# A change to a kernel

A Trainium2 kernel in raw Bass. Each change is traced through the code before it is run; then its result is given, and at the end why.

## The inputs

The reference program's inputs, by name, type and shape:

~~~text
x: float32 [16, 100, 256]
ctx_768: float32 [16, 361, 192]
L0_xattn_Wq: float32 [256, 256]
L0_xattn_bq: float32 [256]
L0_xattn_Wk: float32 [192, 256]
L0_xattn_bk: float32 [256]
L0_xattn_Wv: float32 [192, 256]
L0_xattn_bv: float32 [256]
L0_xattn_Wo: float32 [256, 256]
L0_xattn_bo: float32 [256]
L0_ffn_router_w: float32 [256, 8]
L0_ffn_w1: float32 [8, 256, 1024]
L0_ffn_b1: float32 [8, 1024]
L0_ffn_w2: float32 [8, 1024, 256]
L0_ffn_b2: float32 [8, 256]
L0_ffn_sw1: float32 [256, 1024]
L0_ffn_sb1: float32 [1024]
L0_ffn_sw2: float32 [1024, 256]
L0_ffn_sb2: float32 [256]
L1_xattn_W_d2v: float32 [256, 192]
L1_xattn_b_d2v: float32 [256]
L1_xattn_W_img: float32 [256, 256]
L1_xattn_b_img: float32 [256]
L1_xattn_W_txt: float32 [256, 256]
L1_xattn_b_txt: float32 [256]
L1_xattn_W_att0: float32 [128, 256]
L1_xattn_b_att0: float32 [128]
L1_xattn_W_att1: float32 [128, 256]
L1_xattn_b_att1: float32 [128]
L1_xattn_W_f1: float32 [1024, 512]
L1_xattn_b_f1: float32 [1024]
L1_xattn_W_f2: float32 [256, 1024]
L1_xattn_b_f2: float32 [256]
L1_ffn_wf: float32 [256, 256]
L1_ffn_uf: float32 [256, 256]
L1_ffn_bf: float32 [256]
L1_ffn_wi: float32 [256, 256]
L1_ffn_ui: float32 [256, 256]
L1_ffn_bi: float32 [256]
L1_ffn_wc: float32 [256, 256]
L1_ffn_uc: float32 [256, 256]
L1_ffn_bc: float32 [256]
L1_ffn_wo: float32 [256, 256]
L1_ffn_uo: float32 [256, 256]
L1_ffn_bo: float32 [256]
L1_ffn_in_c: float32 [256]
~~~

## The kernel

This version passes the check below. Parts that the changes do not touch are left out, as marked.

~~~python
from contextlib import ExitStack
import concourse.bass as bass
from concourse import mybir
F32 = mybir.dt.float32
BF16 = mybir.dt.bfloat16
F16 = mybir.dt.float16
I32 = mybir.dt.int32
ALU = mybir.AluOpType
ACT = mybir.ActivationFunctionType
AX = mybir.AxisListType
RMAX = bass.bass_isa.ReduceOp.max
STAGE = 4
B, T, C = 16, 100, 256
NTOK = B * T
KV, CK = 361, 192
CC = C // 128
# ... lines 17 to 21 left out
E, FF = 8, 1024
CAP = -(-2 * 5 * NTOK // (4 * E))
CT = CAP // 4
FC = FF // 128
# ... lines 26 to 28 left out
def wait(eng, sem, value):
    if isinstance(value, int) and value <= 0:
        return
    eng.wait_ge(sem, value)
def build(nc, a, out):
    ctx = ExitStack()
    with ctx:
# ... lines 36 to 39 left out
        bank = [ctx.enter_context(nc.psum_tensor(f"bank{n}", [128, 512], F32)) for n in range(8)]
        x = sb("x", [T, B, C])
        xn = sb("xn", [T, B, C])
        xnT = sb("xnT", [128, CC, NTOK])
# ... lines 44 to 70 left out
        oscale = sb("oscale", [128, 8])
# ... lines 72 to 75 left out
        WEIGHTS = [("d2v", KC, 2, C), ("img", 128, CC, C), ("txt", 128, CC, C), ("att0", 128, CC, 128),
                   ("att1", 128, CC, 128), ("f1", 128, 4, FF), ("f2", 128, FC, C)]
        D2V, IMG, TXT, ATT, F1, F2 = 0, 1, 2, 3, 5, 6
        w_q = [sb(f"wq_{name}", [rows_, k, n], BF16) for name, rows_, k, n in WEIGHTS]
# ... lines 80 to 91 left out
        def ln_vector(v, k):
# ... lines 93 to 101 left out
            v.tensor_scalar(vareps[:, :], meanvar[:, :, 1], LN_EPS, None, ALU.add).then_inc(ln_var, 1)
# ... lines 103 to 105 left out
            for b in range(B):
                v.tensor_scalar(xn[:, b, :], x[:, b, :], meanvar[:, b, 0:1], rstd[:, b:b + 1],
                                ALU.subtract, ALU.mult).then_inc(ln_xn, 1)
# ... lines 109 to 141 left out
        NG, GT = 4, NTOK // 4
        NB = NG + E
        xs_d = nc.dram_tensor("slots_in", (E * CAP + 2 * NTOK, C), F32, kind="Internal").ap()
# ... lines 145 to 147 left out
        sw2 = sbb("sw2", [128, FC, C])
# ... lines 149 to 208 left out
        def split_weight(v, name):
            raw, (hi, lo) = w_in_[name]
            vs.inc(v.tensor_scalar(hi[:, :, :], raw[:, :, :], WS, None, ALU.mult))
            vs.sync(v)
            v.scalar_tensor_tensor(lo[:, :, :], raw[:, :, :], WS, hi[:, :, :], ALU.mult, ALU.subtract).then_inc(w_sp, 1)
# ... lines 214 to 226 left out
        def k_scalar(s, b, p, c):
            s.wait_ge(k_mm, 2 * b + c + 1)
            wait(s, k_l, 2 * b + c - 1)
            s.activation(k32[c][:, :], UB_[:, 0:KV], ACT.Identity, scale=1.0 / WS, bias=bk_col[:, c:c + 1]
                         ).then_inc(k_32, 1)
        def k_vector(v, b, p, c):
            v.wait_ge(k_32, 2 * b + c + 1)
            wait(v, k_out, 32 * b)
# ... lines 235 to 238 left out
        def q_tensor(pe, b, p):
            wait(pe, m_t, 2 * b - 1)
            for c in range(CC):
                n = 0
                for k in range(CC):
                    for i, j in TERMS:
                        src = xh if j == 0 else xl
                        mm = pe.matmul(UB_[:, c * T:(c + 1) * T], wq[i][:, k, c * 128:(c + 1) * 128],
                                       src[:, k, bass.ds(b * T, T)], start=(c == 0 and n == 0), stop=(n == 5),
                                       skip_group_check=True)
                        n += 1
            mm.then_inc(q_mm, 1)
        def q_scalar(s, b, p):
            s.wait_ge(q_mm, b + 1)
            wait(s, q_l, b)
# ... lines 254 to 265 left out
        def q_vector(v, b, p):
            v.wait_ge(q_32, b + 1)
            wait(v, q_out, 16 * b)
# ... lines 269 to 273 left out
        def v_tensor(pe, b, p, u, free):
            pe.wait_ge(*free)
            for j in ((0, 1), (2,))[u]:
                n = 0
                for k in range(2):
                    for i, w in TERMS:
                        mm = pe.matmul(UB_[0:v_rows(j), j % 2 * C:(j % 2 + 1) * C],
                                       ctxp[p][i][:, k, j * KT:j * KT + v_rows(j)], wv[w][:, k, :],
                                       start=(j != 1 and n == 0), stop=(n == 5), skip_group_check=True)
# ... lines 283 to 293 left out
        def v_vector(v, b, p, u):
            v.wait_ge(v_h, 2 * b + u + 1)
            (src, hi), lo = v_views(p, u, 0), v_views(p, u, 1)[1]
            v.scalar_tensor_tensor(lo, src, 1.0 / WS, hi, ALU.mult, ALU.subtract).then_inc(v_l, 1)
        def m_vector(v, b, p, half):
            v.wait_ge(m_max, H * b + 8 * half + 8)
            wait(v, m_l, 2 * b + half)
            v.tensor_scalar(m32c[:, :], m32[p][:, half * 8:half * 8 + 8], CLAMP, -CLAMP, ALU.min, ALU.max).then_inc(m_c, 1)
            v.wait_ge(m_c, 2 * b + half + 1)
            wait(v, m_mm, 2 * b + half)
# ... lines 304 to 312 left out
        def o_scalar(s, b):
            s.wait_ge(a_pv, H * (b + 1))
            wait(s, o_n, b)
# ... lines 316 to 319 left out
        def den_scalar(s, b):
            s.wait_ge(o_mm, b + 1)
            wait(s, o_n, b)
            s.copy(rden[:, :], UB_[:, 0:HG * T]).then_inc(o_d, 1)
        def o_vector(v, b, g):
# ... lines 325 to 328 left out
            if g == HG - 1:
                v.wait_ge(o_r, HG * (b + 1))
                wait(v, o_l, b)
                v.tensor_tensor(on32[:, :], o32[:, :], rden[:, :], ALU.mult).then_inc(o_n, 1)
        def oh_scalar(s, b):
            s.wait_ge(o_n, b + 1)
            wait(s, y_mm0, b)
# ... lines 336 to 349 left out
        def y_vector(v, b):
# ... lines 351 to 354 left out
            v.scalar_tensor_tensor(xb, UB_[0:T, 0:C], 1.0 / WS, xb, ALU.mult, ALU.add).then_inc(y_x, 1)
        def s_tensor(pe, b, t, p, h):
            if h % 8 == 0:
                pe.wait_ge(*((kq_in[p], 96 * (t + 1)) if h == 0 else (k1_in[p], 48 * (t + 1))))
            wait(pe, m_max, H * b + h - 1)
# ... lines 360 to 364 left out
        def t_tensor(pe, b, p, h):
            wait(pe, a_ph, H * b + h - 3)
            for j in range(KJ):
                i = pe.matmul(TB_[h % 4][0:KT, j * T:(j + 1) * T], ks[p][:, h, j * KT:(j + 1) * KT], qs[p][:, h, :],
                              start=(j == 0), stop=False, skip_group_check=True)
# ... lines 370 to 374 left out
        def sub_tensor(pe, b, p, h):
# ... lines 376 to 378 left out
            for j in range(KJ):
                i = pe.matmul(TB_[h % 4][0:KT, j * T:(j + 1) * T], pick_h[:, h % 8, :], mT[p][h // 8][:, :],
                              start=False, stop=True, skip_group_check=True)
            i.then_inc(a_t, 1)
        def pv_tensor(pe, b, p, h):
            if h == 0:
                pe.wait_ge(v_l, 2 * b + 2)
                wait(pe, o_32, b)
            pe.wait_ge(a_pl, H * b + h + 1)
            r, n = HR * (h % 4), 0
            for j in range(KJ):
                m = v_rows(j)
                for pp, vv in TERMS:
                    i = pe.matmul(OB_[r:r + HR, h // 4 * T:(h // 4 + 1) * T], vp[p][vv][0:m, j, h, :],
                                  (ph if pp == 0 else pl)[h % 4][0:m, j, :], start=(h < 4 and n == 0), stop=(n == 8),
                                  skip_group_check=True)
                    n += 1
            i.then_inc(a_pv, 1)
        def exp_scalar(s, b, h):
            g = H * b + h
            s.wait_ge(a_t, g + 1)
            wait(s, a_pl, g - 1)
            src = TB_[h % 4][0:KT, 0:KJ * T].rearrange("p (j t) -> p j t", j=KJ)
            s.activation(p32[h % 2][:, :, :], src, ACT.Exp, scale=float(D) ** -0.5)
            wait(s, a_pv, g - 3)
# ... lines 404 to 408 left out
        def c_scalar(s, b, p, t):
            s.wait_ge(ctx_in[p], 16 * (t + 1))
            wait(s, v_mm, 2 * (b - 1))
# ... lines 412 to 426 left out
        def a_tensor(pe, b, t, p, last):
            q = 1 - p
            for h in range(H):
                t_tensor(pe, b, p, h)
                if h == 1:
                    pe.wait_ge(v_l, 2 * b + 2)
                    wait(pe, y_x, b - 1)
# ... lines 434 to 526 left out
        def a_sync(sp, b, t, p):
            wait(sp, kq_in[p], 96 * t)
            wait(sp, k1_in[p], 48 * t)
            for c in range(CC):
# ... lines 531 to 534 left out
                if c == 0:
                    wait(sp, a_s, H * (b - 1))
# ... lines 537 to 543 left out
        def context_load(sp, b, p):
            wait(sp, c_l, b - 1)
# ... lines 546 to 560 left out
        w2 = [sr(f"w2_{p}", [128, FC, C]) for p in range(2)]
# ... lines 562 to 564 left out
        hT = [sr(f"hT{p}", [128, FC, CAP]) for p in range(2)]
        NX = CC * NTOK // C
# ... lines 567 to 599 left out
        def route_tensor(pe):
            pe.wait_ge(wb_in, 16 * 3)
            pe.wait_ge(ln_ev, 2 * (B // 2))
            for b in range(B):
                for k in range(CC):
                    i = pe.matmul(bank[0][0:T, b * E:(b + 1) * E], xnT[:, k, b * T:(b + 1) * T], rw[:, k, :],
                                  start=(b == 0 and k == 0), stop=(k == 1), skip_group_check=True)
            i.then_inc(r_log, 1)
        def place_tensor(pe):
            for n in range(2):
# ... lines 610 to 612 left out
                pe.matmul(o, upper[:, :], flat, start=True, stop=False, skip_group_check=True)
                for d in range(1, B):
                    i = pe.matmul(bank[n][0:T, d * E:B * E], ones_b[:, :], flat[:, 0:(B - d) * E],
                                  start=False, stop=(d == B - 1), skip_group_check=True)
                if n == 0:
                    for b in range(B):
                        i = pe.matmul(bank[7][0:T, 0:E], ones_b[:, :], onehot[0][:, b, :],
                                      start=(b == 0), stop=(b == B - 1), skip_group_check=True)
                i.then_inc(r_pos, 1)
        def route_vector(v):
# ... lines 623 to 634 left out
            step(v.tensor_reduce(esum[:, :], hit[:, :, :], AX.X, ALU.add))
            step(v.reciprocal(erec[:, :], esum[:, :]))
            step(v.tensor_tensor(gates[:, :, :], hit[:, :, :], bt(erec), ALU.mult))
            for n in range(2):
# ... lines 639 to 641 left out
                step(v.tensor_tensor(slot_e[:, :, :], hit[:, :, :], rank_b, ALU.mult))
# ... lines 643 to 645 left out
                if n == 0:
                    step(v.tensor_scalar(onehot_n[:, :, :], onehot[0][:, :, :], -1.0, 1.0, ALU.mult, ALU.add))
                    step(v.tensor_tensor(score[:, :, :], gates[:, :, :], onehot_n[:, :, :], ALU.mult))
# ... lines 649 to 651 left out
            step(v.tensor_tensor(pos2[:, :, :], pos[1], count1[:, None, :].broadcast_to(BE), ALU.add))
            for n, q in ((0, pos[0]), (1, pos2[:, :, :])):
                step(v.tensor_scalar(hit[:, :, :], q, float(CAP), None, ALU.is_lt))
                step(v.tensor_tensor(mask[n][:, :, :], hit[:, :, :], onehot[n][:, :, :], ALU.mult))
                step(v.tensor_tensor(slot_e[:, :, :], gates[:, :, :], mask[n][:, :, :], ALU.mult))
                step(v.tensor_reduce(gate[n][:, :], slot_e[:, :, :], AX.X, ALU.add))
                step(v.tensor_tensor(slot_e[:, :, :], q, base_b, ALU.add))
                step(v.tensor_tensor(slot2[:, :, :], slot_e[:, :, :], mask[n][:, :, :], ALU.mult))
                step(v.tensor_reduce(slot_f[:, :], slot2[:, :, :], AX.X, ALU.add))
                step(v.tensor_reduce(kept[:, :], mask[n][:, :, :], AX.X, ALU.add))
                step(v.tensor_scalar(kept[:, :], kept[:, :], -1.0, 1.0, ALU.mult, ALU.add))
                step(v.tensor_scalar(lost[:, :], const[0:T, C_TRASH:C_TRASH + B], float(n * NTOK), None, ALU.add))
                step(v.tensor_tensor(lost[:, :], lost[:, :], kept[:, :], ALU.mult))
                v.tensor_copy(back[n][:, :], slot_f[:, :])
                step(v.tensor_tensor(lost[:, :], lost[:, :], slot_f[:, :], ALU.add))
                v.tensor_copy(into[n][:, :], lost[:, :]).then_inc(r_idx, 1)
            step(v.tensor_tensor(gsum[:, :], gate[0][:, :], gate[1][:, :], ALU.add))
            step(v.tensor_scalar(gsum[:, :], gsum[:, :], 1.1920929e-07, None, ALU.max))
            step(v.reciprocal(gsum[:, :], gsum[:, :]))
            for n in range(2):
                i = v.tensor_tensor(weight[n][:, :], gate[n][:, :], gsum[:, :], ALU.mult)
            step(i)
        def blk_hidden(pe, n, p, shared):
            w = sw1 if shared else w1[p]
            for f in range(FC):
                wait(pe, f_s, FC * n + f - 1)
# ... lines 678 to 683 left out
        def blk_out(pe, n, p, shared):
            m = T if shared else CT
            w = sw2 if shared else w2[p]
            pe.wait_ge(f_s, FC * n + FC)
            for j in range(4):
                wait(pe, f_y, 4 * n + j - 1)
                o = bank[5 + j % 2][0:m, 0:C]
                for f in range(FC):
                    i = pe.matmul(o, hT[p][:, f, j * m:(j + 1) * m], w[:, f, :], start=(f == 0),
                                  stop=(f == FC - 1 and not shared))
                if shared:
                    i = pe.matmul(o, ones_row[:, 0:T], row("L0_ffn_sb2"), start=False, stop=True)
                i.then_inc(f_o, 1)
        def blk_turn(pe, e, t, p):
            pe.wait_ge(xe_in[p], 16 * (t + 1))
            wait(pe, f_x, CC * e)
            for c in range(CC):
                for j in range(4):
                    i = pe.transpose(bank[c][:, j * CT:(j + 1) * CT], xe[p][:, j, c * 128:(c + 1) * 128],
                                     ident[0:CT, 0:CT])
                i.then_inc(f_t, 1)
        def blk_scalar(s, n, p, shared):
            m = GT if shared else CAP
            at = COLS["L0_ffn_sb1" if shared else "L0_ffn_b1"][0]
            for f in range(FC):
                s.wait_ge(f_h, FC * n + f + 1)
                if f == 0:
                    wait(s, f_o, 4 * (n - 1))
                bias = cols[:, at + f:at + f + 1] if shared else cols[:, bass.ds(at + (n - NG) * FC + f, 1)]
                s.activation(hT[p][:, f, 0:m], bank[2 + f % 2][:, 0:m], ACT.Silu, bias=bias).then_inc(f_s, 1)
        def blk_vector(v, n, t, p, shared):
            for j in range(4):
                v.wait_ge(f_o, 4 * n + j + 1)
                if shared:
                    b = 4 * n + j
                    v.scalar_tensor_tensor(x[:, b, :], bank[5 + j % 2][0:T, 0:C], 0.1, x[:, b, :],
                                           ALU.mult, ALU.add).then_inc(f_y, 1)
                else:
                    if j == 0:
                        v.wait_ge(we_in[p], 48 * (t + 1))
                        v.wait_ge(ys_out[p], 16 * (E // 2 + t))
                    v.tensor_tensor(ye[p][:, j, :], bank[5 + j % 2][0:CT, 0:C], b2[p][:, :],
                                    ALU.add).then_inc(f_y, 1)
        def turn_vector(v, e, p):
            wait(v, f_h, FC * (e + NG - 1))
            for c in range(CC):
                v.wait_ge(f_t, CC * e + c + 1)
                v.tensor_copy(xeT[p][:, c, :], bank[c][:, 0:CAP]).then_inc(f_x, 1)
        def over_experts(eng, body):
            with eng.Fori(0, E // 2 - 1) as t:
                for p in range(2):
                    body(2 * t + p, t, p, False)
            for p in range(2):
                body(E - 2 + p, E // 2 - 1, p, p == 1)
        w1_d = a["L0_ffn_w1"].rearrange("e (k p) f -> e p k f", p=128)
        w2_d = a["L0_ffn_w2"].rearrange("e (f p) c -> e p f c", p=128)
        slots = xs_d[0:E * CAP, :].rearrange("(e p j) c -> e p j c", e=E, p=CT)
        slots_y = ys_d.rearrange("(e p j) c -> e p j c", e=E, p=CT)
        def expert_weights(q, e, p):
            def at(d):
                return d[e] if isinstance(e, int) else d[bass.ds(e, 1)].rearrange("o p a b -> (o p) a b")
            q.dma_start(w1[p][:, :, :], at(w1_d)).then_inc(we_in[p], 16)
            q.dma_start(w2[p][:, :, :], at(w2_d)).then_inc(we_in[p], 16)
            q.dma_start(b2[p][:, :], a["L0_ffn_b2"][bass.ds(e, 1), :].broadcast_to((CT, C))).then_inc(we_in[p], 16)
        def expert_slots(q, e, p):
            q.dma_start(xe[p][:, :, :], slots[e] if isinstance(e, int) else
                        slots[bass.ds(e, 1)].rearrange("o p j c -> (o p) j c")).then_inc(xe_in[p], 16)
        ctx_r.close()
        ctx_b.close()
        ctx_c = ctx.enter_context(ExitStack())
        def sc_(name, shape, dt=F32):
            return ctx_c.enter_context(nc.sbuf_tensor(name, shape, dt))
        NKV = B * KV
        area1 = sc_("area1", [128, FC * NTOK])
        area2 = sc_("area2", [128, CC * NKV])
        area3 = sc_("area3", [128, CC * (NKV + 2)], BF16)
        fused = sc_("fused", [128, CC, NTOK])
        att_b = [sc_(f"att_b{r}", [KT, 128]) for r in range(2)]
        f2_b = sc_("f2_b", [T, C])
        flat = xn[0:3, :, :].rearrange("p b c -> p (b c)")
        gb_raw, gb_rest = flat[:, 0:3 * C], flat[:, 3 * C:6 * C]
        gb_part = [flat[:, (6 + 2 * n) * C:(8 + 2 * n) * C].bitcast(BF16)[:, 0:3 * C] for n in range(3)]
        ctx_f = area1[0:KC, 0:2 * NKV].rearrange("p (c n) -> p c n", c=2)
        vis_f = area2[:, :].rearrange("p (c n) -> p c n", c=CC)
        img_f = area1[:, 0:CC * NKV].rearrange("p (c n) -> p c n", c=CC)
# ... lines 769 to 775 stand in the diff
        at2 = [0]
        def over_vis(rows_, *shape):
            n = shape[0] * (shape[1] if len(shape) == 2 else 1)
            v = area2[0:rows_, at2[0]:at2[0] + n]
            at2[0] += n
            if len(shape) == 2:
                v = v.rearrange("p (a b) -> p a b", a=shape[0])
            return v
        Q = 4
        kvT = [over_vis(128, KV) for _ in range(Q)]
        kvt = [over_vis(KT, KJ, 128) for _ in range(Q)]
        neg_s = [over_vis(T, KV) for _ in range(Q)]
        prob = [over_vis(T, KP) for _ in range(Q)]
# ... lines 789 to 794 stand in the diff
        c_b_in = sem("c_b_in")
        w_sum, w_tot = sem("w_sum"), sem("w_tot")
        stage_in = [sem(f"stage_in{p}") for p in range(2)]
        stage_used = sem("stage_used")
        q_max, q_all, q_scale = sem("q_max"), sem("q_all"), sem("q_scale")
        c_p1, c_q, c_mm, c_ev, c_pm = (sem(f"c_{n}") for n in ("p1", "q", "mm", "ev", "pm"))
        n_k, n_v, n_ke, n_ve, n_f, n_s, n_sc, n_e, n_r, n_p, n_t, n_pte, n_o, n_u = (
            sem(f"n_{n}") for n in ("k", "v", "ke", "ve", "f", "s", "sc", "e", "r", "p", "t", "pte", "o", "u"))
        h_mm, h_ev, h_p1, h_q2, y_mm, y_ev, pad_set = (sem(f"h_{n}") for n in ("mm", "ev", "p1", "q2", "ymm", "yev", "pad"))
        gb_in, gb_set = sem("gb_in"), sem("gb_set")
        x_moe = sem("x_moe")
        def quant_scale(v, k, products):
            v.wait_ge(q_all, k + 1)
            vs.inc(v.tensor_scalar(iscale[:, k:k + 1], gmax[:, k:k + 1], 1e-8, 1.0 / 127.0, ALU.max, ALU.mult))
            vs.sync(v)
            i = v.reciprocal(iinv[:, k:k + 1], iscale[:, k:k + 1])
            for at_, w in products:
                i = v.tensor_tensor(oscale[:, at_:at_ + 1], iscale[:, k:k + 1], wscale[:, w:w + 1], ALU.mult)
            i.then_inc(q_scale, 1)
            v.wait_ge(q_scale, k + 1)
        def quant_max(v, k, parts):
            vs.sync(v)
            v.tensor_reduce(cmax[:, k:k + 1], pmax[:, 0:parts], AX.X, ALU.max).then_inc(q_max, 1)
        def quant_gpsimd(g, ks_):
            for k in ks_:
                g.wait_ge(q_max, k + 1)
                g.partition_all_reduce(gmax[:, k:k + 1], cmax[:, k:k + 1], 128, RMAX).then_inc(q_all, 1)
        RAW = [[(n, 0, WEIGHTS[n][2]) for n in range(5)], [(F1, 0, 2)], [(F1, 2, 4)], [(F2, 0, FC)]]
        EARLY = [[("sum", 0), ("sum", 1), ("ctx", 0), ("ctx", 1)], [("sum", 2), ("sum", 3), ("ctx", 2), ("ctx", 3)],
                 [("sign", 0), ("sign", 1), ("ctx", 4), ("ctx", 5)], [("sign", 2), ("sign", 3), ("ctx", 6), ("ctx", 7)]]
        arrived = {}
        def raw_views(item, p):
            at = 0
            for n, lo, hi in RAW[item]:
                rows_, m = WEIGHTS[n][1], WEIGHTS[n][3]
                yield n, lo, hi, stage[p][0:rows_, at:at + (hi - lo) * m].rearrange("p (k n) -> p k n", n=m)
                at += (hi - lo) * m
        def ctx_view(p):
            return stage[p][0:KC, 0:4 * KV].rearrange("p (c n) -> p c n", c=2)
        def early_loads(sp):
            ctx_all = a["ctxT"].rearrange("(c p) n -> p c n", c=2)
            total = [0, 0]
            for i, (kind, item) in enumerate(it for group in EARLY for it in group):
                p = i % 2
                wait(sp, stage_used, i - 1)
                if i == 14:
                    sp.wait_ge(scat, 16 * 2 * B)
                    for e in range(2):
                        expert_slots(sp, e, e)
                if kind == "ctx":
                    sp.dma_start(ctx_view(p), ctx_all[:, :, item * 2 * KV:(item + 1) * 2 * KV]).then_inc(stage_in[p], 16)
                    total[p] += 16
                else:
                    for n, lo, hi, view in raw_views(item, p):
                        name, rows_ = WEIGHTS[n][0], WEIGHTS[n][1]
                        sp.dma_start(view, a[f"L1_xattn_W_{name}"].rearrange("(k p) n -> p k n", p=rows_)[:, lo:hi, :]
                                     ).then_inc(stage_in[p], 16)
                        total[p] += 16
        def early_vector(v, group):
            if group == 0:
                total = [0, 0]
                for i, (kind, item) in enumerate(it for gr in EARLY for it in gr):
                    total[i % 2] += 16 * (1 if kind == "ctx" else len(RAW[item]))
                    arrived[i] = total[i % 2]
                v.memset(wsum[:, :], 0.0)
                vs.inc(v.memset(pmax[:, :], 0.0))
                vs.sync(v)
            if group == 2:
                v.wait_ge(w_tot, 1)
                for n, (name, rows_, k, m) in enumerate(WEIGHTS):
                    i = v.tensor_scalar(wscale[:, n:n + 1], bank[7][:, n:n + 1], 1.0 / (rows_ * k * m), 1e-5,
                                        ALU.mult, ALU.max)
                vs.inc(i)
                vs.sync(v)
                v.tensor_scalar(wthr[:, :], wscale[:, :], 0.5, None, ALU.mult)
                vs.inc(v.tensor_scalar(wneg[:, :], wscale[:, :], -0.5, None, ALU.mult))
                vs.sync(v)
            for at, (kind, item) in enumerate(EARLY[group]):
                i = 4 * group + at
                p = i % 2
# ... lines 875 to 878 left out
                elif kind == "sum":
                    for n, lo, hi, view in raw_views(item, p):
                        to = n if lo == 0 else 7
                        done = v.tensor_reduce(wsum[0:WEIGHTS[n][1], to:to + 1], view, AX.XY, ALU.add,
                                               apply_absolute_value=True)
                else:
                    for n, lo, hi, view in raw_views(item, p):
                        rows_, q = WEIGHTS[n][1], w_q[n][:, lo:hi, :]
# ... lines 887 to 891 left out
            if group == 1:
                v.tensor_tensor(wsum[:, F1:F1 + 1], wsum[:, F1:F1 + 1], wsum[:, 7:8], ALU.add).then_inc(w_sum, 1)
# ... lines 894 to 910 left out
        def lin_round_vector(v, n, src, dst):
            def body(b, t, p):
                v.wait_ge(c_p1, B * n + b + 1)
                v.tensor_scalar(dst[:, :, bass.ds(b * KV, KV)], src[:, :, bass.ds(b * KV, KV)], -MAGIC, None,
                                ALU.add).then_inc(c_q, 1)
            run(v, B, 0, 0, 1, body)
        def lin_tensor(pe, n, w, src):
            def body(b, t, p):
                pe.wait_ge(c_q, B * n + b + 1)
                for c in range(CC):
                    wait(pe, c_ev, 2 * (B * n + b) + c - 3)
# ... lines 922 to 941 left out
        def att_tensor(pe):
            def body(t, *_):
                for r in range(2):
                    n = 8 * t + 4 * r
                    for q in range(Q):
                        b = 4 * t + q
                        wait(pe, n_u, n + q - 3)
                        for k in range(CC):
                            i = pe.matmul(bank[q][:, 0:KV], w_q[ATT + r][:, k, :],
                                          img_q[:, k, bass.ds(b * KV, KV)], start=(k == 0), stop=(k == 1))
                        i.then_inc(n_k, 1)
                        for j in range(KJ):
                            for k in range(CC):
                                i = pe.matmul(bank[4 + q][0:KT, j * 128:(j + 1) * 128],
                                              img_q[:, k, bass.ds(b * KV + j * KT, KT)], w_q[ATT + r][:, k, :],
                                              start=(j == 0 and k == 0), stop=(k == 1), skip_group_check=True)
# ... lines 958 to 961 left out
                        pe.matmul(bank[q][0:T, 0:KV], f12[q], kvT[q], start=True, stop=True).then_inc(n_s, 1)
                    for q in range(Q):
                        pe.wait_ge(n_ve, n + q + 1)
                        pe.wait_ge(n_p, n + q + 1)
                        for j in range(KJ):
                            i = pe.transpose(bank[4 + q][0:KT, j * T:(j + 1) * T],
                                             prob[q][:, j * KT:(j + 1) * KT], ident[0:T, 0:T])
                        i.then_inc(n_t, 1)
                    for q in range(Q):
                        pe.wait_ge(n_pte, n + q + 1)
                        for j in range(KJ):
                            i = pe.matmul(bank[q][:, 0:T], kvt[q][:, j, :], probT[q][:, j, :],
                                          start=(j == 0), stop=(j == KJ - 1))
                        i.then_inc(n_o, 1)
            run(pe, B // Q, 1, 0, 1, body)
        def att_scalar(s):
            def body(t, *_):
                for r in range(2):
                    n = 8 * t + 4 * r
                    for q in range(Q):
                        s.wait_ge(n_k, n + q + 1)
                        s.activation(kvT[q], bank[q][:, 0:KV], ACT.Identity, scale=oscale[:, ATT + r:ATT + r + 1],
                                     bias=col(f"L1_xattn_b_att{r}")).then_inc(n_ke, 1)
                    for q in range(Q):
                        s.wait_ge(n_sc, n + q + 1)
                        s.activation(prob[q][:, 0:KV], neg_s[q], ACT.Exp, scale=-1.0, bias=small[:, 0, q:q + 1],
                                     accum_out=small[:, 1, q:q + 1]).then_inc(n_e, 1)
                    for q in range(Q):
                        s.wait_ge(n_t, n + q + 1)
                        s.copy(probT[q], bank[4 + q][0:KT, 0:KJ * T].rearrange("p (j t) -> p j t", j=KJ)
                               ).then_inc(n_pte, 1)
            run(s, B // Q, 0, 0, 1, body)
        def att_vector(v):
            def body(t, *_):
                for r in range(2):
                    n = 8 * t + 4 * r
                    for q in range(Q):
                        tok = bass.ds((4 * t + q) * T, T)
                        v.wait_ge(n_v, n + q + 1)
                        v.scalar_tensor_tensor(kvt[q], bank[4 + q][0:KT, 0:KJ * 128].rearrange("p (j c) -> p j c", j=KJ),
                                               oscale[0:KT, ATT + r:ATT + r + 1],
                                               att_b[r][:, None, :].broadcast_to((KT, KJ, 128)),
                                               ALU.mult, ALU.add).then_inc(n_ve, 1)
                        wait(v, n_u, n + q - 3)
                        v.tensor_tensor(f12[q], fused[:, 0, tok], fused[:, 1, tok], ALU.add).then_inc(n_f, 1)
                    for q in range(Q):
                        v.wait_ge(n_s, n + q + 1)
                        v.tensor_scalar(neg_s[q], bank[q][0:T, 0:KV], -float(C) ** -0.5, None, ALU.mult, ALU.min,
                                        accum_out=small[:, 0, q:q + 1]).then_inc(n_sc, 1)
                    for q in range(Q):
                        v.wait_ge(n_e, n + q + 1)
                        v.reciprocal(small[:, 2, q:q + 1], small[:, 1, q:q + 1]).then_inc(n_r, 1)
                        v.wait_ge(n_r, n + q + 1)
                        v.tensor_scalar(prob[q][:, 0:KV], prob[q][:, 0:KV], small[:, 2, q:q + 1], None,
                                        ALU.mult).then_inc(n_p, 1)
                    for q in range(Q):
                        tok = bass.ds((4 * t + q) * T, T)
                        v.wait_ge(n_o, n + q + 1)
                        v.scalar_tensor_tensor(fused[:, :, tok], bank[q][:, None, 0:T].broadcast_to((128, CC, T)), 0.1,
                                               fused[:, :, tok], ALU.mult, ALU.add).then_inc(n_u, 1)
            run(v, B // Q, 1, 0, 1, body)
        def layer2_tensor(pe):
            lin_tensor(pe, 0, w_q[D2V], ctx_q)
            lin_tensor(pe, 1, w_q[IMG], vis_q)
            ln_tensor(pe, 2)
            pe.wait_ge(h_q2, 1)
            for n in range(8):
                for k in range(CC):
                    i = pe.matmul(bank[n][:, 0:GT], w_q[TXT][:, k, (n // 4) * 128:(n // 4 + 1) * 128],
                                  txt_q[:, k, (n % 4) * GT:(n % 4 + 1) * GT], start=(k == 0), stop=(k == 1))
                i.then_inc(h_mm, 1)
            pe.wait_ge(c_q, 3 * B)
            pe.wait_ge(h_ev, 8)
            att_tensor(pe)
            pe.wait_ge(h_q2, 2)
            for n in range(4 * FC):
                f, g = n // 4, n % 4
                if n >= 8:
                    pe.wait_ge(h_ev, n + 1)
                for k in range(4):
# ... lines 1042 to 1054 stand in the diff
                if b % 4 == 0:
                    s.wait_ge(c_ctx_in[b // 4], 16)
                part = ctx_f[:, :, b * KV:(b + 1) * KV]
                s.activation(part, part, ACT.Copy, scale=iinv[0:KC, CTX:CTX + 1], bias=MAGIC).then_inc(c_p1, 1)
            lin_scalar(s, 0, vis_f, oscale[:, D2V:D2V + 1], col("L1_xattn_b_d2v"), False)
            lin_round_scalar(s, 1, VIS, vis_f, 128)
            lin_scalar(s, 1, img_f, oscale[:, IMG:IMG + 1], col("L1_xattn_b_img"), True)
            lin_round_scalar(s, 2, IMG_, img_f, 128)
            ln_scalar(s, 2, xnT)
            s.wait_ge(q_scale, TEXT + 1)
            s.activation(xnT[:, :, :], xnT[:, :, :], ACT.Copy, scale=iinv[:, TEXT:TEXT + 1], bias=MAGIC).then_inc(h_p1, 1)
            for n in range(8):
                s.wait_ge(h_mm, n + 1)
                s.activation(fused[:, n // 4, (n % 4) * GT:(n % 4 + 1) * GT], bank[n][:, 0:GT], ACT.Identity,
                             scale=oscale[:, TXT:TXT + 1], bias=col("L1_xattn_b_txt")[:, n // 4:n // 4 + 1]
                             ).then_inc(h_ev, 1)
            s.wait_ge(pad_set, 1)
            att_scalar(s)
            s.wait_ge(q_scale, CAT + 1)
            s.activation(fused[:, :, :], fused[:, :, :], ACT.Copy, scale=iinv[:, CAT:CAT + 1], bias=MAGIC)
            s.activation(avg_q[:, :, :], avg[:, :, :], ACT.Copy, scale=iinv[:, CAT:CAT + 1], bias=MAGIC).then_inc(h_p1, 1)
            for n in range(4 * FC):
                f, g = n // 4, n % 4
                s.wait_ge(h_mm, 8 + n + 1)
                s.activation(h_f[:, f, g * GT:(g + 1) * GT], bank[n % 8][:, 0:GT], ACT.Relu,
                             scale=oscale[:, F1:F1 + 1], bias=col("L1_xattn_b_f1")[:, f:f + 1]).then_inc(h_ev, 1)
            s.wait_ge(q_scale, HID + 1)
            for f in range(FC):
                s.activation(h_f[:, f, :], h_f[:, f, :], ACT.Copy, scale=iinv[:, HID:HID + 1], bias=MAGIC
                             ).then_inc(h_p1, 1)
        def combine_vector(v):
            v.wait_ge(f_y, 4 * NB)
            for b in range(B + 1):
                if b > 0:
                    vs.sync(v)
                    i = v.scalar_tensor_tensor(x[:, b - 1, :], pick(1, b - 1), weight[1][:, b - 1:b],
                                               x[:, b - 1, :], ALU.mult, ALU.add)
                if b < B:
                    v.wait_ge(got[b], 32)
                    i = v.scalar_tensor_tensor(x[:, b, :], pick(0, b), weight[0][:, b:b + 1], x[:, b, :],
                                               ALU.mult, ALU.add)
                vs.inc(i)
            vs.sync(v)
            v.memset(lmax[:, :], 0.0).then_inc(x_moe, 1)
        def layer2_vector(v):
            vs.sync(v)
            lin_round_vector(v, 0, ctx_f, ctx_q)
            lin_max_vector(v, 0, vis_f)
            quant_max(v, VIS, B)
            quant_scale(v, VIS, [(IMG, IMG)])
            lin_round_vector(v, 1, vis_f, vis_q)
            lin_max_vector(v, 1, img_f)
# ... lines 1107 to 1113 stand in the diff
            v.wait_ge(ln_ev, 3 * (B // 2))
            vs.inc(v.tensor_reduce(pmax[:, 0:1], xnT[:, :, :], AX.XY, ALU.max, apply_absolute_value=True))
            quant_max(v, TEXT, 1)
# ... lines 1117 to 1122 stand in the diff
            vs.inc(v.memset(img_q[:, :, NKV:NKV + 2], 0.0))
            v.wait_ge(h_ev, 8)
            v.wait_ge(c_b_in, 48)
            att_vector(v)
            v.wait_ge(n_u, 2 * B)
            v.tensor_reduce(pmax[:, 0:1], fused[:, :, :], AX.XY, ALU.max, apply_absolute_value=True)
            vs.inc(v.tensor_reduce(pmax[:, 1:2], avg[:, :, :], AX.XY, ALU.max, apply_absolute_value=True))
            quant_max(v, CAT, 2)
            quant_scale(v, CAT, [(F1, F1)])
            v.wait_ge(h_p1, 2)
            v.tensor_scalar(cat_q[:, 0:CC, :], fused[:, :, :], -MAGIC, None, ALU.add)
            for c in range(CC):
                i = v.tensor_scalar(cat_q[:, CC + c, :].rearrange("p (b t) -> p b t", b=B),
                                    avg_q[:, c, :, None].broadcast_to((128, B, T)), -MAGIC, None, ALU.add)
            i.then_inc(h_q2, 1)
            for n in range(4 * FC):
                f, g = n // 4, n % 4
                v.wait_ge(h_ev, 8 + n + 1)
                vs.inc(v.tensor_reduce(pmax[:, n:n + 1], h_f[:, f, g * GT:(g + 1) * GT], AX.X, ALU.max))
            quant_max(v, HID, 4 * FC)
            vs.inc(v.tensor_tensor(x[:, :, :], x[:, :, :], f2_b[:, None, :].broadcast_to((T, B, C)), ALU.add))
            quant_scale(v, HID, [(F2, F2)])
            for f in range(FC):
                v.wait_ge(h_p1, 2 + f + 1)
# ... lines 1147 to 1156 stand in the diff
            for n in range(3):
                src = gb_rest if n else gb_raw
                vs.inc(v.tensor_copy(gb_part[n][:, :], src[:, :]))
                vs.sync(v)
                if n < 2:
                    vs.inc(v.tensor_tensor(gb_rest[:, :], src[:, :], gb_part[n][:, :], ALU.subtract))
                    vs.sync(v)
            vs.inc(v.tensor_scalar(gate_b[:, :], gb_part[0][:, :], ident[0:3, 0:1], None, ALU.mult))
            for n in range(1, 3):
                vs.sync(v)
                vs.inc(v.scalar_tensor_tensor(gate_b[:, :], gb_part[n][:, :], ident[0:3, n:n + 1], gate_b[:, :],
                                              ALU.mult, ALU.add))
            v.memset(ones_3[:, :], 1.0).then_inc(gb_set, 1)
        def layer2_loads(sp):
            for p in range(2):
                sp.wait_ge(ys_out[p], 16 * E)
            ctx_all = a["ctxT"].rearrange("(c p) n -> p c n", c=2)
            for i in range(B // 4):
                at = slice(i * 4 * KV, (i + 1) * 4 * KV)
                sp.dma_start(ctx_f[:, :, at], ctx_all[:, :, at]).then_inc(c_ctx_in[i], 16)
            sp.wait_ge(x_moe, 1)
            for r in range(2):
                sp.dma_start(att_b[r][:, :], a[f"L1_xattn_b_att{r}"].rearrange("(o n) -> o n", o=1).broadcast_to((KT, 128))
                             ).then_inc(c_b_in, 16)
            sp.dma_start(f2_b[:, :], a["L1_xattn_b_f2"].rearrange("(o n) -> o n", o=1).broadcast_to((T, C))
                         ).then_inc(c_b_in, 16)
            sp.wait_ge(ln_tr, 3 * (B // 2))
            for n, g in enumerate(GATES):
                sp.dma_start(gb_raw[:, n * C:(n + 1) * C], a[f"L1_ffn_b{g}"].rearrange("(o n) -> o n", o=1
                             ).broadcast_to((3, C))).then_inc(gb_in, 16)
        ctx_c.close()
        stack_d = ctx.enter_context(ExitStack())
        def sd_(name, shape, dt=F32):
            return stack_d.enter_context(nc.sbuf_tensor(name, shape, dt))
        wx = {g: sd_(f"wx_{g}", [128, CC, C]) for g in GATES + ["o"]}
        wu = {g: sd_(f"wu_{g}", [128, CC, C]) for g in GATES + ["o"]}
        cell = sd_("cell", [128, CC, T])
        cand = sd_("cand", [128, CC, T])
        sig = sd_("sig", [128, 2 * CC, T])
        keep = sd_("keep", [128, CC, T])
        new = sd_("new", [128, CC, T])
        hT_ = sd_("hT_", [128, CC, NTOK])
        cuo = sd_("cuo", [128, CC, T])
        d_w_in, d_half, d_tr = sem("d_w_in"), sem("d_half"), sem("d_tr")
        d_can, d_gat, d_tanh, d_sig, d_t, d_c, d_wo, d_wev, d_uo, d_sum, d_th, d_x = (
            sem(f"d_{n}") for n in ("can", "gat", "tanh", "sig", "t", "c", "wo", "wev", "uo", "sum", "th", "x"))
        def gate_out(p, n, c):
            return bank[2 * p + (n > 0)][:, ((max(n, 1) - 1) * CC + c) * T:((max(n, 1) - 1) * CC + c + 1) * T]
        def cell_tensor(pe):
            def inputs(t, p):
                wait(pe, d_sig, t - 1)
                for n, g in enumerate(GATES):
                    for c in range(CC):
                        for k in range(CC):
                            pe.matmul(gate_out(p, n, c), wx[g][:, k, c * 128:(c + 1) * 128],
                                      xnT[:, k, bass.ds(t * T, T)], start=(n < 2 and c == 0 and k == 0),
                                      stop=False, skip_group_check=True)
                        pe.matmul(gate_out(p, n, c), gate_b[:, (n * CC + c) * 128:(n * CC + c + 1) * 128],
                                  ones_3[:, 0:T], start=False, stop=False, skip_group_check=True)
            def body(t, _, p, last=False):
                pe.wait_ge(d_c, t + 1)
                for n, g in enumerate(GATES):
                    for c in range(CC):
                        for k in range(CC):
                            i = pe.matmul(gate_out(p, n, c), wu[g][:, k, c * 128:(c + 1) * 128], cell[:, k, :],
                                          start=False, stop=(k == 1), skip_group_check=True)
                    if n == 0:
                        i.then_inc(d_can, 1)
                i.then_inc(d_gat, 1)
                if not (isinstance(t, int) and t == B - 1):
                    inputs(t + 1, 1 - p)
                wait(pe, d_wev, t - 1)
                for j in range(CC):
                    for k in range(CC):
                        i = pe.matmul(bank[4 + p][:, j * T:(j + 1) * T], wx["o"][:, k, j * 128:(j + 1) * 128],
                                      xnT[:, k, bass.ds(t * T, T)], start=(j == 0 and k == 0), stop=(k == 1),
                                      skip_group_check=True)
                i.then_inc(d_wo, 1)
            inputs(0, 0)
            run(pe, B, 2, 2, 2, body)
            pe.wait_ge(d_c, B + 1)
            for c in range(CC):
                for k in range(CC):
                    pe.matmul(bank[6][:, c * T:(c + 1) * T], wu["o"][:, k, c * 128:(c + 1) * 128], cell[:, k, :],
                              start=(c == 0 and k == 0), stop=False, skip_group_check=True)
                i = pe.matmul(bank[6][:, c * T:(c + 1) * T], row("L1_ffn_bo")[:, c * 128:(c + 1) * 128],
                              ones_row[:, 0:T], start=False, stop=True, skip_group_check=True)
            i.then_inc(d_uo, 1)
            for b in range(B):
                pe.wait_ge(d_th, b // 4 + 1)
                wait(pe, d_x, b // 2 - 5)
# ... lines 1248 to 1265 left out
        def cell_vector(v):
            v.wait_ge(d_w_in, 16 * 8)
            for g in GATES + ["o"]:
                i = v.tensor_scalar(wu[g][:, :, :], wu[g][:, :, :], 0.5, None, ALU.mult)
            i.then_inc(d_half, 1)
            v.tensor_scalar(cell[:, :, :], col("L1_ffn_in_c")[:, :, None].broadcast_to((128, CC, T)), 2.0, None,
                            ALU.mult).then_inc(d_c, 1)
            def body(t, _, p):
# ... lines 1274 to 1276 left out
                v.scalar_tensor_tensor(keep[:, :, :], sig[:, 0:CC, :], 1.0, cell[:, :, :], ALU.add, ALU.mult)
                v.scalar_tensor_tensor(new[:, :, :], sig[:, CC:2 * CC, :], 1.0, cand[:, :, :], ALU.add, ALU.mult
                                       ).then_inc(d_t, 1)
                v.wait_ge(d_t, t + 1)
                v.scalar_tensor_tensor(cell[:, :, :], keep[:, :, :], 0.5, new[:, :, :], ALU.mult, ALU.add).then_inc(d_c, 1)
# ... lines 1282 to 1289 left out
            for g in range(4):
                for c in range(CC):
                    h4 = hT_[:, c, g * GT:(g + 1) * GT].rearrange("p (b t) -> p b t", b=4)
                    i = v.tensor_tensor(h4, h4, cuo[:, c, None, :].broadcast_to((128, 4, T)), ALU.add)
                i.then_inc(d_sum, 1)
            for n in range(B // 2):
                v.wait_ge(d_tr, n + 1)
                v.tensor_tensor(x[:, 2 * n:2 * n + 2, :], x[:, 2 * n:2 * n + 2, :],
                                bank[n % 6][0:T, :].rearrange("p (b c) -> p b c", b=2), ALU.add).then_inc(d_x, 1)
        def cell_loads(sp):
            sp.wait_ge(h_q2, 2 + FC)
# ... lines 1301 to 1309 left out
        def finish(sp):
# ... lines 1311 to 1314 left out
            elif STAGE == 3:
                sp.wait_ge(y_ev, B)
# ... lines 1317 to 1362 left out
        def _(g):
# ... lines 1364 to 1383 left out
            g.tensor_tensor(x[:, :, :], x[:, :, :], ybias_b[:, None, :].broadcast_to((T, B, C)), ALU.add).then_inc(x_bias, 1)
# ... lines 1385 to 1614 left out
~~~

## The check

Each version is built for the chip and then run in the instruction-level simulator with its race detector on. The run must end, and the outputs must be finite and agree with the reference within bounds. A version can fail by a data race, a semaphore race, a deadlock, NaN or inf, wrong values, a read of memory that it has not written, or a refusal by the build. The simulator fills memory that was never written with NaN and refuses most reads of bytes that still belong to an earlier tile.

## Change 1, to the kernel above

~~~diff
--- before.py
+++ after.py
@@ -769,7 +769,6 @@
         ctx_q = area3[0:KC, :].rearrange("p (c n) -> p c n", c=2)
         vis_q = area3[:, :].rearrange("p (c n) -> p c n", c=CC)
         img_q = vis_q
-        txt_q = area1[:, 0:CC * NTOK // 2].bitcast(BF16).rearrange("p (c n) -> p c n", c=CC)
         h_f = area1[:, :].rearrange("p (f n) -> p f n", f=FC)
         h_q = area2[:, 0:FC * NTOK // 2].bitcast(BF16).rearrange("p (f n) -> p f n", f=FC)
         cat_q = area3[:, 0:2 * CC * NTOK].rearrange("p (c n) -> p c n", c=2 * CC)
@@ -789,6 +788,7 @@
         probT = [over_vis(KT, KJ, T) for _ in range(Q)]
         f12 = [over_vis(128, T) for _ in range(Q)]
         small = over_vis(T, 3, Q)
+        txt_q = over_vis(128, CC * NTOK // 2).bitcast(BF16).rearrange("p (c n) -> p c n", c=CC)
         MAGIC = 12582912.0
         CTX, VIS, IMG_, TEXT, CAT, HID = range(6)
         c_ctx_in = [sem(f"c_ctx_in{i}") for i in range(B // 4)]
@@ -1042,13 +1042,15 @@
                     i = pe.matmul(bank[n % 8][:, 0:GT], w_q[F1][:, k, f * 128:(f + 1) * 128],
                                   cat_q[:, k, g * GT:(g + 1) * GT], start=(k == 0), stop=(k == 3))
                 i.then_inc(h_mm, 1)
-            pe.wait_ge(h_q2, 2 + FC)
-            for b in range(B):
-                wait(pe, y_ev, b - 3)
-                for f in range(FC):
-                    i = pe.matmul(bank[b % 4][0:T, 0:C], h_q[:, f, b * T:(b + 1) * T], w_q[F2][:, f, :],
-                                  start=(f == 0), stop=(f == FC - 1))
-                i.then_inc(y_mm, 1)
+            pe.wait_ge(h_ev, 8 + 4 * FC)
+            for f in range(FC):
+                pe.wait_ge(h_q2, 2 + f + 1)
+                for b in range(B):
+                    i = pe.matmul(bank[b // 2][0:T, b % 2 * C:(b % 2 + 1) * C], h_q[:, f, b * T:(b + 1) * T],
+                                  w_q[F2][:, f, :], start=(f == 0 and b % 2 == 0), stop=(f == FC - 1),
+                                  skip_group_check=True)
+                    if f == FC - 1 and b % 2:
+                        i.then_inc(y_mm, 1)
         def layer2_scalar(s):
             s.wait_ge(q_scale, CTX + 1)
             for b in range(B):
@@ -1107,7 +1109,6 @@
             quant_max(v, IMG_, B)
             vs.inc(v.tensor_scalar(avg[:, :, :], avg_sum[:, :, :], 1.0 / KV, None, ALU.mult))
             quant_scale(v, IMG_, [(ATT, ATT), (ATT + 1, ATT + 1)])
-            lin_round_vector(v, 2, img_f, img_q)
             combine_vector(v)
             v.wait_ge(x_moe, 1)
             ln_vector(v, 2)
@@ -1117,6 +1118,7 @@
             quant_scale(v, TEXT, [(TXT, TXT)])
             v.wait_ge(h_p1, 1)
             v.tensor_scalar(txt_q[:, :, :], xnT[:, :, :], -MAGIC, None, ALU.add).then_inc(h_q2, 1)
+            lin_round_vector(v, 2, img_f, img_q)
             for q in range(Q):
                 i = v.memset(prob[q][:, KV:KP], 0.0)
             i.then_inc(pad_set, 1)
@@ -1147,10 +1149,10 @@
                 v.tensor_scalar(h_q[:, f, :], h_f[:, f, :], -MAGIC, None, ALU.add).then_inc(h_q2, 1)
             gate_bias_vector(v)
             vs.sync(v)
-            for b in range(B):
-                v.wait_ge(y_mm, b + 1)
-                v.scalar_tensor_tensor(x[:, b, :], bank[b % 4][0:T, 0:C], oscale[0:T, F2:F2 + 1], x[:, b, :],
-                                       ALU.mult, ALU.add).then_inc(y_ev, 1)
+            for b in range(0, B, 2):
+                v.wait_ge(y_mm, b // 2 + 1)
+                v.scalar_tensor_tensor(x[:, b:b + 2, :], bank[b // 2][0:T, :].rearrange("p (b c) -> p b c", b=2),
+                                       oscale[0:T, F2:F2 + 1], x[:, b:b + 2, :], ALU.mult, ALU.add).then_inc(y_ev, 2)
             v.wait_ge(y_ev, B)
         def gate_bias_vector(v):
             v.wait_ge(gb_in, 48)
~~~

### Trace

1. The hunks in order.
 - Hunk 1 removes `txt_q` from `area1`, columns 0 to 1599 in fp32 units.
 - Hunk 2 carves `txt_q` from `area2` with `over_vis`, after `small`.
 - Hunk 3 changes the F2 matmuls on PE: `f` becomes the outer loop, outputs go to half-banks `bank[b // 2]`, the wait on `y_ev` goes, waits on `h_ev` and per-`f` `h_q2` come, and `y_mm` counts pairs.
 - Hunks 4 and 5 move `lin_round_vector(v, 2, img_f, img_q)` from before `combine_vector` to after the `txt_q` write (`area1` to `area3`, `c_p1`, `c_q`).
 - Hunk 6 makes the vector eviction work on pairs of `b`, with `then_inc(y_ev, 2)`.

2. Does `txt_q` fit in `area2`? `area2` has 2*16*361 = 11552 fp32 columns. KJ, KT and KP are defined in lines left out. The two pad columns of `img_q` and KV = 361 fit KJ = 3, KT = 121, KP = 363. The carving is then kvT 1444, kvt 1536, neg_s 1444, prob 1452, probT 1200, f12 400, small 12, ending at 7488. `txt_q` takes 1600 more and ends at 9088. No tensor grows, and the bitcast gives 3200 bf16 columns, rearranged to 2 x 1600 as before.

3. Whose bytes does `txt_q` overwrite? Columns 7488 to 9087 belong to `vis_f`. The scalar engine writes `vis_f` in `lin_scalar(s, 0, ...)` and rounds it in place. The vector engine reads it last in `lin_round_vector(v, 1, vis_f, vis_q)`, where each trip waits `c_p1 >= B + b + 1`. After the last trip all scalar writes to `vis_f` are covered. Before the `txt_q` write the vector engine also passes `quant_scale(v, VIS, ...)`, IMG_, the combine and several `vs.sync` points, and PE consumes `vis_q`, not `vis_f`. The old bytes are dead.

4. Does a later writer hit `txt_q` while PE reads it? The attention scratch stops at 7488. `h_q` covers 8*1600/2 = 6400 columns. Neither reaches 7488. PE reads `txt_q` after `pe.wait_ge(h_q2, 1)`, which the `txt_q` instruction itself increments. Write-before-read holds.

5. Was the old order of `lin_round_vector(2)` needed elsewhere? Formerly `txt_q` shared `area1` with `img_f`, so rounding had to come first. With `txt_q` in `area2`, writing it leaves `img_f` intact. The next writer of `area1` is `h_f`, by scalar, after PE passes `h_q2 >= 2`. That increment comes from the vector engine after attention, behind the moved rounding. `img_f` therefore survives until read.

6. Does the delayed rounding overwrite `vis_q` (same `area3` bytes) under PE? Each rounding trip waits `c_p1 >= 2*B + b + 1`. Scalar issues those increments after IMG_ quantisation, which needs every `img_f` eviction, and each of those needs the PE matmul that read `vis_q`. The reads are finished. `cat_q`, also in `area3`, is written only after `n_u >= 2*B`.

7. Could the move deadlock? Vector now goes combine, `ln_vector(v, 2)`, `ln_ev`, TEXT scale, `h_p1 >= 1`, `txt_q`, then rounding. Scalar goes `lin_round_scalar(s, 2, ...)`, `ln_scalar`, `xnT` rounding (`h_p1`). PE goes `lin_tensor(1)`, `ln_tensor(2)`, `h_q2 >= 1`, TXT matmuls, then `c_q >= 3*B` = 48. No printed wait on `c_q` for rounding 2 stands before that point. The inside of `lin_round_scalar` is left out; its counterpart in the printed lines needs only the `c_p1` it supplies. PE's TXT matmuls no longer follow the rounding, yet attention still does, through `c_q`.

8. `img_q` pad: the memset of columns 5776 and 5777 stays after the rounding, and those columns are not rounded (last trip ends at 16*361 = 5776). PE reads them only for b = 15, so t = 3, q = 3, first at n = 24, after `n_u >= 24`, which comes from vector instructions after that memset and its `vs.inc`. The order is kept.

9. Hunk 3, bank reuse. F1 ran over banks 0 to 7 with 32 outputs, and scalar adds one `h_ev` per eviction: 8 from TXT plus 32 = 40. `pe.wait_ge(h_ev, 8 + 4 * FC)` is 40, so every bank has been evicted before F2 writes it. Nothing else reads those F1 results in PSUM; vector takes its maxima from `h_f` in SBUF.

10. Hunk 3, `h_q2`. `txt_q` makes 1, `cat_q` makes 2, and `h_q[:, f, :]` makes 3 to 10. f = 0 waits for 3, f = 4 for 7, f = 7 for 10. The slice read at each f is the slice just signalled; vector writes other slices meanwhile.

11. Do two groups in one bank destroy each other? At f = 0, b = 0 has `start=True` on bank 0, columns 0:256, partitions 0 to 99. The Trainium skill's PSUM page states that such a matmul clears the bits of the whole bank over the quadrants written. b = 1 has start False, finds columns 256:512 clear and overwrites. At f = 1, b = 0 no longer starts, since the condition includes `f == 0`, so both halves accumulate. b = 14 and 15 do the same in bank 7. The columns are disjoint, 512 fp32 fill a bank exactly, and `skip_group_check` is given. This is the idiom that page allows. The halves get the right sums over 8 values of f.

12. `y_mm`: increments fall at f = 7 for b = 1, 3, ..., 15, eight in all. Vector waits 1 to 8. The skill's TensorE page says that matmuls complete in program order, so the increment on b = 1 covers b = 0 too. While vector reads bank 0, PE writes banks 1 to 7 and never returns to bank 0, so there is no bank collision.

13. The removed wait `y_ev, b - 3` protected four rotating banks. With eight banks each filled once, no reuse exists inside F2. The next PE user is the layer norm after F2 or `inputs(0, 0)` of the cell, whose `xnT` depends on vector's `x`, and vector ends with `v.wait_ge(y_ev, B)`. The driver and the body of `ln_tensor` are left out, but new `xnT` data cannot exist before that.

14. Hunk 6 operands: `x[:, b:b + 2, :]` is 100 x 2 x 256; the bank view is 100 x 2 x 256; the pointer scalar is `oscale[0:T, ...]`. Only one tensor input is in PSUM, the output is fp32 SBUF, and the in-place use of `x` has equal patterns. All start at partition 0. The bias add into `x` ends in `vs.inc`, and `vs.sync(v)` stands before the loop.

15. Is `then_inc(y_ev, 2)` a fault? Eight times 2 is 16 = B, which meets `v.wait_ge(y_ev, B)` and the printed `sp.wait_ge(y_ev, B)`. The skill's overview says compute semaphores go by 1, as against 16 for DMA; it states no refusal of 2 by a compute instruction. This leaves some doubt about the builder, not a traced failure. Any wait at an intermediate count would only be met with both rows ready.

16. `cell_loads` starts at `h_q2 >= 2 + FC`, so it may overlap F2 as before. wx and wu are 8 tensors of 2048 bytes, 16384 in all. If `stack_d` starts where `ctx_c` did, they lie in `area1` (51200 bytes), whose `h_f` is fully read at that count. `h_q` in `area2` is still being read by PE, but it lies beyond. F2 no longer starting late does not alter this.

17. Weighing: no fault follows from the printed lines. The riskiest new access is the half-bank accumulation, closed by `start=(f == 0 and b % 2 == 0)` together with the `h_ev` wait of 40. Next is `txt_q` over dead `vis_f`, closed by the `c_p1` waits of rounding 1 for the scalar writes and by the later `vs.sync` points for the vector engine's own reads. The remaining doubt is the increment by 2 and the lines left out. The forecast is that the version passes.

Verdict before the run: it passes the check (chance of passing: 88 in 100).

### Result

The version passed the check.

## Why change 1 passed

A near version failed with a data race:

~~~text
RaceCondition: Single-core race (core 0)
READ(area1) without proper synchronization with prior op WRITE(area1) which is DVE instruction #1246, but this READ is only synchronized with DVE instructions through #1245.
Prior Instruction I-1549 : DVE TensorScalarPtr wait:S[h_p1]>=1 out=[dt.bfloat16@area1_set:[[25600, 128], [1, 3200]]] in=[dt.float32@xnT_set:[[3200, 128], [1, 3200]], -12582912] op0=AluOpType.add reverse0=False op1=AluOpType.bypass reverse1=False apply_transpose=False is_tensor_scalar_addr=False is_scalar_tensor_tensor=False is_tensor_tensor_scan=False negate_second_output=False  update:S[h_q2]++1
[cut]
~~~

From that version to this one:

~~~diff
--- before.py
+++ after.py
@@ -770,5 +770,4 @@
         vis_q = area3[:, :].rearrange("p (c n) -> p c n", c=CC)
         img_q = vis_q
-        txt_q = area1[:, 0:CC * NTOK // 2].bitcast(BF16).rearrange("p (c n) -> p c n", c=CC)
         h_f = area1[:, :].rearrange("p (f n) -> p f n", f=FC)
         h_q = area2[:, 0:FC * NTOK // 2].bitcast(BF16).rearrange("p (f n) -> p f n", f=FC)
@@ -790,4 +789,5 @@
         f12 = [over_vis(128, T) for _ in range(Q)]
         small = over_vis(T, 3, Q)
+        txt_q = over_vis(128, CC * NTOK // 2).bitcast(BF16).rearrange("p (c n) -> p c n", c=CC)
         MAGIC = 12582912.0
         CTX, VIS, IMG_, TEXT, CAT, HID = range(6)
~~~

The riskiest part is moving `lin_round_vector(v, 2, img_f, img_q)` behind the write of `txt_q`. The rounding reads `img_f`, which is `area1[:, 0:CC * NKV]`. The near version kept `txt_q` in `area1[:, 0:CC * NTOK // 2]`, columns 0 to 1599. The write `v.tensor_scalar(txt_q[:, :, :], xnT[:, :, :], -MAGIC, ...)` then landed on `img_f` bytes that the moved rounding had not yet read.

The message names that write: DVE `I-1549`, `area1`, 3200 bf16 elements, `update:S[h_q2]++1`. The later read is not named; likely it is the first rounding trip, also on DVE, whose wait `v.wait_ge(c_p1, B * n + b + 1)` covers scalar work and not DVE #1246. The two versions differ only in where `txt_q` lies. By the code's overlap, a wait alone would not have saved it: for c = 0 the write covers b = 0 to 3 and 156 columns of b = 4 (values not run).

The line that keeps this version right is `txt_q = over_vis(128, CC * NTOK // 2)`, which puts it in `area2` after `small`, on `vis_f` bytes last read by rounding 1. In the passing kernel before the change, the same shared bytes were protected because the rounding of `img_f` stood before `combine_vector(v)`, ahead of the `txt_q` write.

On a chip. No chip run of this version is shown, and a pass in the simulator leaves that open.

The trace in hindsight. The forecast was right. Step 5 decided it: it saw that a `txt_q` in `area1` forces the rounding of `img_f` to come first, which is what the near version's race shows. Step 3 closed the other side, the dead `vis_f` bytes.

The recount agrees: the scratch ends at 7488 and `txt_q` at 9088 of 11552; `h_ev` reaches 40; `h_q2` runs to 10; eight increments of 2 make 16.

The result settles step 15's doubt for the build and simulator: `then_inc(y_ev, 2)` is accepted. Step 2 inferred KJ, KT and KP. Step 7 rested on the left-out `lin_round_scalar` lines, step 13 on the left-out `ln_tensor`, and step 16 on an assumed stack start.

To carry over. When a read of one view is moved behind a write of another, compare the columns both views take from the same underlying buffer. If they overlap, check that the written view has been moved to bytes whose last reader has already run.
